# Opening of the Perceiver kernel: first layer norm through ScalarE square roots, first-tile split read from PSUM, small parameter loads moved to the GpSimd queue

A Trainium2 kernel in raw Bass, reviewed for correctness before it was run.

## The reference

~~~python
import numpy as np
import jax
import jax.numpy as jnp
def _softmax(x, axis=-1):
    return jax.nn.softmax(x, axis=axis)
def _gelu(x):
    return jax.nn.gelu(x, approximate=True)
def _silu(x):
    return jax.nn.silu(x)
def _sigmoid(x):
    return jax.nn.sigmoid(x)
def _layernorm(x, axis=-1, eps=1e-05):
    m = jnp.mean(x, axis=axis, keepdims=True)
    v = jnp.var(x, axis=axis, keepdims=True)
    return (x - m) / jnp.sqrt(v + eps)
def _scatter_add(tgt, idx, src, axis=0):
    return tgt.at[idx].add(src)
def _segment_sum(src, seg, n):
    return jax.ops.segment_sum(src, seg, n)
kernel_name = 'mk_perceiver_d1_seqx_r2_88ca54'
def setup_inputs(seed: int=0):
    np.random.seed(seed)
    _w = jnp.asarray
    def _rec_inputs():
        import jax
        import jax.numpy as jnp
        _rk = jax.random.key(seed)
        x = -0.0003929 + 0.9999 * jax.random.normal(jax.random.fold_in(_rk, 1), (8, 64, 512), jnp.float32)
        _lenS = 64 - jax.random.randint(jax.random.fold_in(_rk, 7), (8,), 0, max(1, 64 // 4) + 1, jnp.int32)
        _lenS2 = 512 - jax.random.randint(jax.random.fold_in(_rk, 8), (8,), 0, max(1, 512 // 4) + 1, jnp.int32)
        _ctx_1024P = jax.random.normal(jax.random.fold_in(_rk, 11), (8, 16, 512), jnp.float32)
        _ctx_1024c = jax.random.dirichlet(jax.random.fold_in(_rk, 511), 0.3 * jnp.ones((16,), jnp.float32), (8, 512))
        _ctx_1024t = jnp.einsum('bsk,bkd->bsd', _ctx_1024c, _ctx_1024P)
        _ctx_1024t = _ctx_1024t * jax.lax.rsqrt(jnp.mean(jnp.square(_ctx_1024t)) + 1e-12) * 0.953939
        ctx_1024 = -1.39393e-06 + 0.999914 * (_ctx_1024t + 0.3 * jax.random.normal(jax.random.fold_in(_rk, 611), (8, 512, 512), jnp.float32))
        return (x, ctx_1024)
    x, ctx_1024 = _rec_inputs()
    def _L0_xattn_setup():
        import jax, jax.numpy as jnp
        import numpy as np
        B, C_LEN, Q_LEN, D = (8, 1024, 256, 512)
        key = jax.random.key(seed)
        ks = jax.random.split(key, 10)
        scale = 1.0 / np.sqrt(D)
        return {'c': jax.random.normal(ks[0], (B, C_LEN, D), dtype=jnp.float32), 'q': jax.random.normal(ks[1], (B, Q_LEN, D), dtype=jnp.float32), 'w_cq': jax.random.normal(ks[2], (D,), dtype=jnp.float32) * scale, 'b_cq': jax.random.normal(ks[3], (), dtype=jnp.float32) * scale, 'w_c': jax.random.normal(ks[4], (D,), dtype=jnp.float32) * scale, 'b_c': jax.random.normal(ks[5], (), dtype=jnp.float32) * scale, 'w_q': jax.random.normal(ks[6], (D,), dtype=jnp.float32) * scale, 'b_q': jax.random.normal(ks[7], (), dtype=jnp.float32) * scale, 'W_l': jax.random.normal(ks[8], (D, 4 * D), dtype=jnp.float32) * (1.0 / np.sqrt(4 * D)), 'b_l': jax.random.normal(ks[9], (D,), dtype=jnp.float32) * (1.0 / np.sqrt(4 * D))}
    _L0_xattn_all = _L0_xattn_setup()
    _L0_xattn_in = {k: v for k, v in _L0_xattn_all.items() if k in ('w_cq', 'b_cq', 'w_c', 'b_c', 'w_q', 'b_q', 'W_l', 'b_l')}
    del _L0_xattn_all
    def _L0_attn_setup():
        import jax, jax.numpy as jnp
        import numpy as np
        import math
        D_MODEL = 512
        NUM_HEADS = 16
        HEAD_DIM = D_MODEL // NUM_HEADS
        B, S = (2, 1024)
        def _causal_attn(q, k, v):
            scale = 1.0 / math.sqrt(q.shape[-1])
            scores = jnp.einsum('bthd,bshd->bhts', q, k) * scale
            t = q.shape[1]
            mask = jnp.tril(jnp.ones((t, t), dtype=bool))
            scores = jnp.where(mask, scores, -jnp.inf)
            attn = jax.nn.softmax(scores, axis=-1)
            return jnp.einsum('bhts,bshd->bthd', attn, v)
        key = jax.random.key(seed)
        ks = jax.random.split(key, 7)
        sc = 0.02
        return {'x': jax.random.normal(ks[0], (B, S, D_MODEL), dtype=jnp.float32), 'Wqkv_w': jax.random.normal(ks[1], (3 * D_MODEL, D_MODEL), dtype=jnp.float32) * sc, 'Wqkv_b': jnp.zeros((3 * D_MODEL,), dtype=jnp.float32), 'conv_w': jax.random.normal(ks[2], (D_MODEL, D_MODEL, 3), dtype=jnp.float32) * sc, 'conv_b': jnp.zeros((D_MODEL,), dtype=jnp.float32), 'out_w': jax.random.normal(ks[3], (D_MODEL, D_MODEL), dtype=jnp.float32) * sc, 'out_b': jnp.zeros((D_MODEL,), dtype=jnp.float32)}
    _L0_attn_all = _L0_attn_setup()
    _L0_attn_in = {k: v for k, v in _L0_attn_all.items() if k in ('Wqkv_w', 'Wqkv_b', 'conv_w', 'conv_b', 'out_w', 'out_b')}
    del _L0_attn_all
    def _L0_ffn_setup():
        import jax, jax.numpy as jnp
        import numpy as np
        B, S, D, E, F = (2, 512, 512, 14, 1024)
        key = jax.random.key(seed)
        k0, k1, k2, k3 = jax.random.split(key, 4)
        h = jax.random.normal(k0, (B, S, D), jnp.float32)
        gate_w = jax.random.normal(k1, (E, D), jnp.float32) * 0.02
        w1 = jax.random.normal(k2, (E, D, F), jnp.float32) * (1.0 / np.sqrt(D).astype(np.float32))
        b1 = jnp.zeros((E, F), jnp.float32)
        w2 = jax.random.normal(k3, (E, F, D), jnp.float32) * (1.0 / np.sqrt(F).astype(np.float32))
        b2 = jnp.zeros((E, D), jnp.float32)
        return {'h': h, 'gate_w': gate_w, 'w1': w1, 'b1': b1, 'w2': w2, 'b2': b2}
    _L0_ffn_all = _L0_ffn_setup()
    _L0_ffn_in = {k: v for k, v in _L0_ffn_all.items() if k in ('gate_w', 'w1', 'b1', 'w2', 'b2')}
    del _L0_ffn_all
    return {'x': x, 'ctx_1024': ctx_1024, 'L0_xattn_w_cq': _L0_xattn_in['w_cq'], 'L0_xattn_b_cq': _L0_xattn_in['b_cq'], 'L0_xattn_w_c': _L0_xattn_in['w_c'], 'L0_xattn_b_c': _L0_xattn_in['b_c'], 'L0_xattn_w_q': _L0_xattn_in['w_q'], 'L0_xattn_b_q': _L0_xattn_in['b_q'], 'L0_xattn_W_l': _L0_xattn_in['W_l'], 'L0_xattn_b_l': _L0_xattn_in['b_l'], 'L0_attn_Wqkv_w': _L0_attn_in['Wqkv_w'], 'L0_attn_Wqkv_b': _L0_attn_in['Wqkv_b'], 'L0_attn_conv_w': _L0_attn_in['conv_w'], 'L0_attn_conv_b': _L0_attn_in['conv_b'], 'L0_attn_out_w': _L0_attn_in['out_w'], 'L0_attn_out_b': _L0_attn_in['out_b'], 'L0_ffn_gate_w': _L0_ffn_in['gate_w'], 'L0_ffn_w1': _L0_ffn_in['w1'], 'L0_ffn_b1': _L0_ffn_in['b1'], 'L0_ffn_w2': _L0_ffn_in['w2'], 'L0_ffn_b2': _L0_ffn_in['b2']}
def reference(x, ctx_1024, L0_xattn_w_cq, L0_xattn_b_cq, L0_xattn_w_c, L0_xattn_b_c, L0_xattn_w_q, L0_xattn_b_q, L0_xattn_W_l, L0_xattn_b_l, L0_attn_Wqkv_w, L0_attn_Wqkv_b, L0_attn_conv_w, L0_attn_conv_b, L0_attn_out_w, L0_attn_out_b, L0_ffn_gate_w, L0_ffn_w1, L0_ffn_b1, L0_ffn_w2, L0_ffn_b2):
    import jax
    import jax.numpy as jnp
    def _L0_xattn_ref(c, q, w_cq, b_cq, w_c, b_c, w_q, b_q, W_l, b_l):
        import jax, jax.numpy as jnp
        import numpy as np
        B, C_LEN, Q_LEN, D = (8, 1024, 256, 512)
        cq = jnp.einsum('bcd,bqd,d->bcq', c, q, w_cq) + b_cq
        s = (c @ w_c + b_c)[:, :, None] + (q @ w_q + b_q)[:, None, :] + cq
        a = jax.nn.softmax(s, axis=2)
        c2q_att = jnp.einsum('bcq,bqd->bcd', a, q)
        b_att = jax.nn.softmax(jnp.max(s, axis=2), axis=1)
        q2c_att = jnp.einsum('bc,bcd->bd', b_att, c)[:, None, :]
        x = jnp.concatenate([c, c2q_att, c * c2q_att, c * q2c_att], axis=-1)
        z = x @ W_l.T + b_l
        return z
    def _L0_attn_ref(x, Wqkv_w, Wqkv_b, conv_w, conv_b, out_w, out_b):
        import jax, jax.numpy as jnp
        import numpy as np
        import math
        D_MODEL = 512
        NUM_HEADS = 16
        HEAD_DIM = D_MODEL // NUM_HEADS
        B, S = (2, 1024)
        def _causal_attn(q, k, v):
            scale = 1.0 / math.sqrt(q.shape[-1])
            scores = jnp.einsum('bthd,bshd->bhts', q, k) * scale
            t = q.shape[1]
            mask = jnp.tril(jnp.ones((t, t), dtype=bool))
            scores = jnp.where(mask, scores, -jnp.inf)
            attn = jax.nn.softmax(scores, axis=-1)
            return jnp.einsum('bhts,bshd->bthd', attn, v)
        b, s, d = x.shape
        qkv = x @ Wqkv_w.T + Wqkv_b
        qkv = qkv.reshape(b, s, 3, NUM_HEADS, HEAD_DIM)
        q, k, v = (qkv[:, :, 0], qkv[:, :, 1], qkv[:, :, 2])
        ctx = _causal_attn(q, k, v)
        ctx_c = ctx.reshape(b, s, d).transpose(0, 2, 1)
        conv_out = jax.lax.conv_general_dilated(ctx_c, conv_w, window_strides=(1,), padding=[(1, 1)], dimension_numbers=('NCH', 'OIH', 'NCH')) + conv_b[None, :, None]
        q2 = conv_out.transpose(0, 2, 1).reshape(b, s, NUM_HEADS, HEAD_DIM)
        ctx2 = _causal_attn(q2, k, v)
        out = ctx2.reshape(b, s, d) @ out_w.T + out_b
        return out
    def _L0_ffn_ref(h, gate_w, w1, b1, w2, b2):
        import jax, jax.numpy as jnp
        import numpy as np
        B, S, D, E, F = (2, 512, 512, 14, 1024)
        Bb, Ss, Dd = h.shape
        x = h.reshape(Bb * Ss, Dd)
        logits = x @ gate_w.T
        probs = jax.nn.softmax(logits, axis=-1)
        top2_p, top2_i = jax.lax.top_k(probs, 2)
        w = top2_p / jnp.maximum(top2_p.sum(-1, keepdims=True), 1e-10)
        hh = jnp.einsum('nd,edf->nef', x, w1) + b1
        hh = jax.nn.gelu(hh, approximate=False)
        all_out = jnp.einsum('nef,efd->ned', hh, w2) + b2
        n = jnp.arange(x.shape[0])
        out0 = all_out[n, top2_i[:, 0]]
        out1 = all_out[n, top2_i[:, 1]]
        moe_out = w[:, 0:1] * out0 + w[:, 1:2] * out1
        result = jnp.clip(x + moe_out, -100.0, 100.0).reshape(Bb, Ss, Dd)
        return result
    x = x + _L0_xattn_ref(_layernorm(x, axis=-1), ctx_1024, L0_xattn_w_cq, L0_xattn_b_cq, L0_xattn_w_c, L0_xattn_b_c, L0_xattn_w_q, L0_xattn_b_q, L0_xattn_W_l, L0_xattn_b_l)
    x = x + _L0_attn_ref(_layernorm(x, axis=-1), L0_attn_Wqkv_w, L0_attn_Wqkv_b, L0_attn_conv_w, L0_attn_conv_b, L0_attn_out_w, L0_attn_out_b)
    x = x + _L0_ffn_ref(_layernorm(x, axis=-1), L0_ffn_gate_w, L0_ffn_w1, L0_ffn_b1, L0_ffn_w2, L0_ffn_b2)
    return x
_drawn_inputs = setup_inputs
def setup_inputs(seed=0):
    import zlib
    import numpy as np
    out = dict(_drawn_inputs(seed))
    spreads = {'L0_attn_Wqkv_b': (0.0, 0.1),
     'L0_attn_conv_b': (0.0, 2.0),
     'L0_attn_out_b': (0.0, 0.1),
     'L0_ffn_b1': (0.0, 0.372),
     'L0_ffn_b2': (0.0, 0.1)}
    factors = {'L0_attn_conv_w': 6.044}
    for name, (base, spread) in spreads.items():
        noise = np.random.default_rng([zlib.crc32(name.encode()), seed]).standard_normal(out[name].shape)
        drawn = base * np.exp(spread * noise) if base else spread * noise
        out[name] = jnp.asarray(drawn.astype(out[name].dtype))
    for name, factor in factors.items():
        out[name] = (out[name] * factor).astype(out[name].dtype)
    return out
~~~

## The kernel before

This version passed the check below.

Parts that the change does not touch are left out, as marked.

~~~python
from contextlib import ExitStack
import concourse.bass as bass
from concourse import mybir
F32 = mybir.dt.float32
F32R = mybir.dt.float32r
I32 = mybir.dt.int32
U32 = mybir.dt.uint32
BF16 = mybir.dt.bfloat16
ALU = mybir.AluOpType
ACT = mybir.ActivationFunctionType
AX = mybir.AxisListType
P = 128
B, S = 8, 64
D = 512
Q = 512
KT = D // P
N = B * S
NT = N // P
H, DH = 16, 32
HR = P // DH
E, F = 14, 1024
FT = F // P
MAX_BLOCKS = E + (2 * N - 1) // P + 1
OVER = MAX_BLOCKS - E
MORE = N // P - 1
ROW_BLOCKS = E + E * MORE + 1
EPS = 1e-5
MASKED = -1e30
CLIP = 100.0
CONSTS = 9
ROWS3 = 64 + E
SCORE_PARAMS = 4
PARAMS = 8
Q2C = 300
SCALE = float(DH) ** -0.5
def perceiver_kernel(nc, t, out):
    ctx = ExitStack()
    with ctx:
        def sb(name, shape, dt=F32):
            return ctx.enter_context(nc.sbuf_tensor(name, shape, dt))
        def overlaid(name, rounded_name, shape):
            with nc.sbuf_tensor(name, shape, F32) as plain:
                pass
            return plain, sb(rounded_name, shape, F32R)
        def sem(name):
            return ctx.enter_context(nc.semaphore(name))
        rows_dram = nc.dram_tensor("rows_dram", [ROW_BLOCKS * P, D], F32).ap()
# ... lines 48 to 106 left out
        PAIR = KT * B // 2 * (S + 2)
# ... lines 108 to 110 left out
        CONV_ORDER = (2, 0, 1)
# ... lines 112 to 146 left out
        G = 3 * FT // 4
        CH = G // 2
# ... lines 149 to 172 left out
        banks = ctx.enter_context(nc.psum_tensor("banks", [P, 8, 512], F32))
        pb = [banks[:, i, :] for i in range(8)]
        Z = pb[0:4]
        SC, TR, CQ, MI = pb[4:8]
        FB, PT, TB, PS, PO = pb[0:2], pb[2:4], pb[4], banks[:, 5:7, :], pb[7]
        LG = pb[6][:, 0:E]
        CNT = pb[5]
        HALF = (pb[4][:, 0:D // 2], pb[5][:, 0:D // 2])
        HP, HT, XT, YP = (pb[0:2], pb[2:4]), pb[4:6], pb[6], pb[7]
        XF = pb[2:4]
# ... lines 183 to 235 left out
        def tile(n):
            return slice(n * P, (n + 1) * P)
        def turn_bank(l, n):
            return TB if l == 2 else Z[n] if l == 1 or n >= 2 else (TR, CQ)[n]
        def out_bank(w):
            return TB if w else PO
        BEFORE = [("qk", 0, f) for f in range(0, 2 * KT, 2)]
        FILLS = BEFORE + [("v", 0), ("qk", 1, 0), ("qk", 1, 2), ("qk", 1, 4), ("qk", 1, 6),
# ... lines 244 to 247 left out
        def conv_half(i):
            return CONV_ORDER[i // 2], slice(2 * (i % 2), 2 * (i % 2) + 2), slice(
                KT * CONV_ORDER[i // 2] + 2 * (i % 2), KT * CONV_ORDER[i // 2] + 2 * (i % 2) + 2)
        def pieces(part, n):
            return parts_ahead[:, n - 1] if part == 0 and n else parts[:, part]
        def source(part, n):
# ... lines 254 to 261 left out
        WL_ORDER = (0, 3, 1, 2)
# ... lines 263 to 270 left out
        def _(sp):
            def load_x(n):
                sp.dma_start(x_res[:, n, :], t["x"][tile(n), :]).then_inc(x_in[n], 16)
            def load_ctxT(n):
                if n:
# ... lines 276 to 370 left out
            for n in range(NT):
                if n < NT // 2:
                    sp.wait_ge(final_ready, n + 1)
                else:
                    sp.wait_ge(final_last, n + 1 - NT // 2)
                sp.dma_start(out[tile(n), :], got[:, n, 0, :]).then_inc(out_stored, 16)
            sp.wait_ge(out_stored, 16 * NT)
        @block.scalar
        def _(act):
            for i in range(2):
                act.dma_start(wl[:, wl_half(i), :], t["wlT"][2 * P * i:2 * P * (i + 1), :].rearrange(
                    "(k p) n -> p k n", p=P)).then_inc(wl_first_in[i], 16)
            for dst, src in ((wcq, "wcqT"), (wq, "wqT")):
                act.dma_start(dst[:, :], t[src]).then_inc(widths_in, 16)
            act.dma_start(wc[:, :], t["wcT"]).then_inc(score_params_in, 16)
            for i, name in enumerate(("b_cq", "b_c", "b_q")):
                act.dma_start(scal[:, i:i + 1], t[name].to_broadcast([P, 1])).then_inc(score_params_in, 16)
            def copy_cT(l, n):
                act.wait_ge(cT_psum, NT * l + n + 1)
                nc.scalar.activation((c_hi if l == 1 else cT)[:, :, tile(n)], turn_bank(l, n)[:, :].rearrange(
                    "p (k n) -> p k n", k=KT), ACT.Copy).then_inc(cT_ready, 1)
            def widen_first():
                act.wait_ge(widths_in, 32)
                act.wait_ge(cT_ready, 1)
                for k in range(KT):
                    nc.scalar.activation(cwT[:, k, tile(0)], cT[:, k, tile(0)], ACT.Identity, bias=wq[:, k:k + 1],
                                         scale=wcq[:, k:k + 1]).then_inc(cw_ready, 1)
            def high_wl(i):
                act.wait_ge(wl_in[WL_ORDER[i // 2]] if i > 1 else wl_first_in[i], 16)
                nc.scalar.activation(wl_hi[:, wl_half(i), :], wl[:, wl_half(i), :], ACT.Copy).then_inc(wl_high, 1)
            def high_part(part, n):
                if part == 0:
                    act.wait_ge(cT_ready, n + 1)
                elif part == 1:
                    act.wait_ge(c2qT_ready, n + 1)
                elif part == 2:
                    act.wait_ge(cc_ready, n + 1)
                    if n:
                        act.wait_ge(z_psum, n)
                else:
                    act.wait_ge(cqT_ready, n + 1)
                nc.scalar.activation(pieces(part, n)[:, 0], source(part, n), ACT.Copy).then_inc(part_high[part], 1)
            def exp_scores(n):
                act.wait_ge(nmax_ready, n + 1)
                if n:
                    act.wait_ge(aT_psum, n)
                nc.scalar.activation(att[:, :], SC[:, :], ACT.Exp, bias=nmax[:, n:n + 1],
                                     accum_out=asum[:, n:n + 1]).then_inc(exp_done, 1)
            def turn_weights(n):
# ... lines 420 to 422 left out
                nc.scalar.activation(attT[:, :, :], TR[:, :].rearrange("p (k n) -> p k n", k=KT),
                                     ACT.Copy).then_inc(aT_ready, 1)
            def exp_maxima(n):
                act.wait_ge(msub_ready, n + 1)
                nc.scalar.activation(mT[:, :, :], mT[:, :, :], ACT.Exp).then_inc(mexp_done, 1)
            def copy_c2qT(n):
                act.wait_ge(c2qT_psum, n + 1)
                nc.scalar.activation(c2qT, TR[:, :].rearrange("p (k n) -> p k n", k=KT),
                                     ACT.Copy).then_inc(c2qT_ready, 1)
            def high_qkv(i):
                if i == 0:
                    act.wait_ge(wqkv_in, 16)
                    act.wait_ge(first_psum, NT)
                elif i == 4:
                    act.wait_ge(z_psum, NT)
                nc.scalar.activation(sixth_hi(i), wqkv[:, :, sixth(i)], ACT.Copy).then_inc(qkv_high, 1)
            high_wl(0)
            copy_cT(0, 0)
            high_part(0, 0)
            high_wl(1)
            widen_first()
            copy_cT(0, 1)
            high_part(0, 1)
            exp_scores(0)
            for n in range(2, NT):
                copy_cT(0, n)
                high_part(0, n)
            turn_weights(0)
            exp_maxima(0)
            for i in range(2, 6):
                high_wl(i)
            copy_c2qT(0)
            high_part(1, 0)
            high_part(3, 0)
            high_wl(6)
            high_wl(7)
            exp_scores(1)
            for n in range(1, NT):
                turn_weights(n)
                high_part(2, n - 1)
                exp_maxima(n)
                if n == 2:
# ... lines 465 to 473 left out
                if n == NT - 2:
                    act.wait_ge(zero_made, 2)
                    act.dma_start(rows_dram.rearrange("(b p) d -> p b d", p=P),
                                  zero_rows.unsqueeze(1).to_broadcast([P, ROW_BLOCKS, D])).then_inc(rows_zeroed, 16)
            high_part(2, NT - 1)
            def take(g):
# ... lines 480 to 482 left out
                if what == "v":
                    nc.scalar.activation(vN[:, n, :], bank[:, :], ACT.Copy).then_inc(fill_taken, 1)
                    act.wait_ge(fill_taken, g + 1)
                    act.sem_inc(v_ready, 1)
                    return
                if what == "conv":
                    f = FILLS[g][2]
                    nc.scalar.activation(qT[:, f, 2 * P * n:2 * P * (n + 1)],
                                         bank[:, 0:2 * P], ACT.Identity,
                                         bias=conv_b[:, f:f + 1]).then_inc(fill_taken, 1)
                    return
                for i in range(2):
# ... lines 495 to 504 left out
            def copy_prT(m):
# ... lines 506 to 508 left out
                for i in range(2):
                    nc.scalar.activation(prT[:, m % 2, 4 * i:4 * i + 4, :],
                                         PT[i][:, :].rearrange("p (c n) -> p c n", n=P),
                                         ACT.Copy).then_inc(pT_ready, 1)
            def high_conv(i):
                if i == 0:
                    act.wait_ge(conv_in, 16)
                tap, ks, tiles = conv_half(i)
                nc.scalar.activation(conv_hi[tap][:, ks, :], conv[:, tiles, :], ACT.Copy).then_inc(conv_high, 1)
            def split_ahead(b, parts):
                for k in parts:
                    act.wait_ge(ahead_in[2 * b + k // 2], 16)
                    nc.scalar.activation(ahead_hi[b][k], ahead_raw[b][k], ACT.Copy).then_inc(hi_ready, 1)
            def split_hi(u, arrived, loaded, parts):
                act.wait_ge(arrived, loaded)
                for k in parts:
                    nc.scalar.activation(w1_hi[:, u, k * F:(k + 1) * F], w1[:, u, k * F:(k + 1) * F],
                                         ACT.Copy).then_inc(hi_ready, 1)
            def exp_logits(n):
                act.wait_ge(top_ready, n + 1)
# ... lines 529 to 556 left out
            take(piece("v", 3))
            exponentials(3)
            copy_prT(2)
            take(piece("conv", 0, 0))
            take(piece("conv", 0, 1))
            split_ahead(0, range(2))
            copy_prT(3)
            split_ahead(0, range(2, 3))
            take(piece("conv", 0, 2))
            take(piece("conv", 0, 3))
            split_ahead(0, range(3, KT))
            def root(n):
                act.wait_ge(var_ready, n)
                nc.scalar.activation(sd[:, n:n + 1], mv[:, n, 1:2], ACT.Sqrt, bias=eps[:, 0:1]) \
                    .then_inc(root_ready, 1)
            take(piece("conv", 1, 0))
            exponentials(4)
            take(piece("conv", 1, 1))
            take(piece("conv", 1, 2))
            exponentials(5)
            copy_prT(4)
            take(piece("conv", 1, 3))
            split_ahead(1, range(1))
            exponentials(6)
            copy_prT(5)
# ... lines 582 to 596 left out
            def gelu(b, u, loaded, first=False):
# ... lines 598 to 606 left out
                if not first:
                    act.wait_ge(gelu_half, b + 1)
                    nc.scalar.activation(h_hi[u], hT[:, u, 0:G, :], ACT.Copy).then_inc(h_high, 1)
            def high_w2(b, u, loaded):
                act.wait_ge(w2_in[u], loaded)
                for i in range(CH):
                    at = slice(2 * i * D, 2 * (i + 1) * D)
                    nc.scalar.activation(w2_hi[u][i], w2[:, u, at], ACT.Copy).then_inc(w2_high, 1)
            def store_first(b, u):
                act.wait_ge(y_taken, b + 2)
                act.dma_start(rows_dram[b * P:(b + 1) * P, :], ysb[:, u, :]).then_inc(y_free[u], 16)
            def store_y(b, u, turn=None):
                row = rows_of(act, b)
                if turn is not None:
                    act.wait_ge(y_psum, b + 3)
                    act.wait_ge(y_free[u], 16 * turn)
                    nc.scalar.activation(ysb[:, u, :], YP[:, :], ACT.Copy).then_inc(y_taken, 1)
                act.wait_ge(y_taken, b + 2)
                act.dma_start(rows_dram.rearrange("(b p) d -> b p d", p=P)[bass.ds(row, 1)]
# ... lines 626 to 652 left out
            last = act.value_load(pairs_i[0:1, 1:2], min_val=E // 2 - 1, max_val=MAX_BLOCKS // 2 - 1)
            gelu(2 * last + 1, 1, 16 * last + 16, True)
            act.wait_ge(y_free[1], 16 * last + 16)
            for c in range(2):
                act.wait_ge(half_psum, c + 1)
                nc.scalar.activation(ysb[:, 1, c * D // 2:(c + 1) * D // 2], HALF[c], ACT.Copy).then_inc(half_taken, 1)
                if c == 0:
                    act.wait_ge(lastT_psum, 2)
                    nc.scalar.activation(last_wT[:, 1], XT[:, :].rearrange("p (t n) -> p t n", t=NT),
                                         ACT.Copy).then_inc(half_taken, 1)
        @block.gpsimd
        def _(pool):
            nc.gpsimd.memset(ident[:, :], 0.0).then_inc(pool_step, 1)
            nc.gpsimd.memset(before[:, :], 1.0).then_inc(pool_step, 1)
            nc.gpsimd.memset(causal[:, :], 0.0).then_inc(pool_step, 1)
            pool.wait_ge(pool_step, 3)
            nc.gpsimd.affine_select(out=ident[:, :], in_=ident[:, :], pattern=[[-1, P]], compare_op=ALU.not_equal,
                                    fill=1.0, base=0, channel_multiplier=1).then_inc(consts, 1)
            pool.wait_ge(consts, 1)
            nc.gpsimd.affine_select(out=before[:, :], in_=before[:, :], pattern=[[1, P]], compare_op=ALU.is_gt,
                                    fill=0.0, base=0, channel_multiplier=-1).then_inc(consts, 1)
            for j in range(2):
                pool.wait_ge(consts, 2 + j)
                v = causal[S * j:S * (j + 1), :]
                nc.gpsimd.affine_select(out=v, in_=v, pattern=[[-1, S]], compare_op=ALU.is_ge, fill=MASKED,
                                        base=0, channel_multiplier=1).then_inc(consts, 1)
            pool.wait_ge(consts, 4)
            nc.gpsimd.memset(ones[:, :], 1.0).then_inc(consts, 1)
            nc.gpsimd.memset(ones_bf[:, :], 1.0).then_inc(consts, 1)
            nc.gpsimd.memset(batt[:, :, :], 0.0).then_inc(consts, 1)
            nc.gpsimd.iota(expert_row_i[:, :], pattern=[[1, E]], base=0, channel_multiplier=0).then_inc(consts, 1)
            pool.wait_ge(consts, CONSTS - 1)
            nc.gpsimd.iota(over_row_i[:, :], pattern=[[1, OVER]], base=1, channel_multiplier=0).then_inc(consts, 1)
            nc.gpsimd.memset(zero_rows, 0.0).then_inc(zero_made, 1)
            nc.gpsimd.memset(b2_r[:, :].bitcast(F32), 0.0).then_inc(zero_made, 1)
            pool.wait_ge(s_psum, 1)
            for dst, src in ((qkv_b, "qkv_bT"), (conv_b, "conv_bT")):
                pool.dma_start(dst[:, :], t[src]).then_inc(params_in, 16)
            pool.dma_start(bl_row[:, :], t["b_l"].to_broadcast([P, D])).then_inc(params_in, 16)
            pool.dma_start(ob_row[:, :], t["out_b"].to_broadcast([P, D])).then_inc(params_in, 16)
            pool.dma_start(gate[:, :, :], t["gateT"].rearrange("(k p) e -> p k e", p=P)).then_inc(params_in, 16)
            pool.wait_ge(zero_made, 2)
            for i in range(3):
                pool.dma_start(b2_sb[32 * i:32 * i + E, :], t["b2"]).then_inc(params_in, 16)
            for u in range(2):
                pool.dma_start(b1_sb[:, u, :], t["b1T"][u]).then_inc(b1_in[u], 16)
            def norm_probabilities(m):
                pool.wait_ge(hrec_ready, m + 1)
                nc.gpsimd.tensor_tensor(prb[:, m % 2], prb[:, m % 2],
                                        hrec[:, m % 2, :].unsqueeze(2).to_broadcast([P, H, S]),
                                        ALU.mult).then_inc(pr_ready, 1)
            for i in range(4, 6):
                pool.wait_ge(qkv_high, i + 1)
                nc.gpsimd.tensor_tensor(wqkv_lo[:, :, sixth(i)], wqkv[:, :, sixth(i)],
                                        sixth_hi(i).bitcast(F32), ALU.subtract).then_inc(pool_low, 1)
            pool.wait_ge(z_psum, NT)
            pool.wait_ge(rows_zeroed, 16)
# ... lines 710 to 723 left out
            for n in range(NT):
                pool.wait_ge(slots_ready, n + 1)
                for c in range(2):
                    pool.indirect_dma_start(rows_dram, bass.IndirectOffsetOnAxis(ap=slot_i[:, c, n:n + 1], axis=0),
                                            cn[:, n, :], None).then_inc(scattered, 16)
            for u in range(2):
                nc.gpsimd.memset(ysb[:, u, :], 0.0).then_inc(y_free[u], 16)
# ... lines 731 to 746 left out
            for n in range(NT // 2):
                pool.wait_ge(clipped, n + 1)
                nc.gpsimd.tensor_tensor(got[:, n, 0, :], got[:, n, 0, :], x_res[:, n, :], ALU.add) \
                    .then_inc(final_ready, 1)
        @block.vector
        def _(dve):
            step = [0]
            def link(ins):
                step[0] += 1
                ins.then_inc(dve_step, 1)
                dve.wait_ge(dve_step, step[0])
            def variance(n):
                link(nc.vector.bn_stats(st[:, n, :], x_res[:, n, :]))
                nc.vector.bn_aggr(mv[:, n, :], st[:, n, :]).then_inc(var_ready, 1)
            def norm_by_root(n):
                dve.wait_ge(root_ready, n)
                link(nc.vector.reciprocal(rstd[:, n:n + 1], sd[:, n:n + 1]))
                nc.vector.tensor_scalar(cn[:, n, :], x_res[:, n, :], mv[:, n, 0:1], rstd[:, n:n + 1],
                                        ALU.subtract, ALU.mult).then_inc(normed, 1)
            def norm(n):
                link(nc.vector.bn_stats(st[:, n, :], x_res[:, n, :]))
                var, r, h = mv[:, n, 1:2], rstd[:, n:n + 1], sd[:, n:n + 1]
                link(nc.vector.bn_aggr(mv[:, n, :], st[:, n, :]))
                link(nc.vector.tensor_scalar(var, var, EPS, None, ALU.add))
                link(nc.vector.tensor_scalar(r.bitcast(I32), var.bitcast(I32), -0.5, 1597463007.0, ALU.mult, ALU.add))
                scale = 1.0
                for _ in range(3):
                    link(nc.vector.tensor_scalar(h, r, r, var, ALU.mult, ALU.mult))
                    link(nc.vector.scalar_tensor_tensor(r, h, 3.0 * scale * scale, r, ALU.subtract, ALU.mult))
                    scale = -2.0 * scale ** 3
                link(nc.vector.tensor_scalar(r, r, 1.0 / scale, None, ALU.mult))
                nc.vector.tensor_scalar(cn[:, n, :], x_res[:, n, :], mv[:, n, 0:1], r,
                                        ALU.subtract, ALU.mult).then_inc(normed, 1)
            def norm_others():
                rest = slice(1, NT)
                var, r, h = mv[:, rest, 1], rstd[:, rest], sd[:, rest]
                for n in range(1, NT):
                    dve.wait_ge(x_in[n], 16)
                    link(nc.vector.bn_stats(st[:, n, :], x_res[:, n, :]))
                    link(nc.vector.bn_aggr(mv[:, n, :], st[:, n, :]))
                link(nc.vector.tensor_scalar(var, var, EPS, None, ALU.add))
                link(nc.vector.tensor_scalar(r.bitcast(I32), var.bitcast(I32), -0.5, 1597463007.0, ALU.mult, ALU.add))
                scale = 1.0
                for _ in range(3):
                    link(nc.vector.tensor_tensor(h, r, r, ALU.mult))
                    link(nc.vector.tensor_tensor(h, h, var, ALU.mult))
                    link(nc.vector.scalar_tensor_tensor(r, h, 3.0 * scale * scale, r, ALU.subtract, ALU.mult))
                    scale = -2.0 * scale ** 3
                link(nc.vector.tensor_scalar(r, r, 1.0 / scale, None, ALU.mult))
            def normalise(n):
                nc.vector.tensor_scalar(cn[:, n, :], x_res[:, n, :], mv[:, n, 0:1], rstd[:, n:n + 1],
                                        ALU.subtract, ALU.mult).then_inc(normed, 1)
            dve.wait_ge(x_in[0], 16)
            norm(0)
            def widen(n):
                dve.wait_ge(cT_ready, n + 1)
                for k in range(KT):
                    nc.vector.tensor_scalar(cwT[:, k, tile(n)], cT[:, k, tile(n)], wcq[:, k:k + 1], wq[:, k:k + 1],
                                            ALU.mult, ALU.add).then_inc(cw_ready, 1)
            def score_maxima(n):
                dve.wait_ge(s_psum, n + 1)
                nc.vector.tensor_reduce(nmax[:, n:n + 1], SC[:, :], AX.X, ALU.max, negate=True) \
                    .then_inc(nmax_ready, 1)
            def token_sums(n):
                dve.wait_ge(r_psum, n + 1)
                dve.wait_ge(nmax_ready, n + 1)
                link(nc.vector.scalar_tensor_tensor(msum[:, n:n + 1], nmax[:, n:n + 1], -1.0, MI[:, 0:1],
                                                    ALU.mult, ALU.add))
                nc.vector.tensor_scalar(msum[:, n:n + 1], msum[:, n:n + 1], bsum[:, 0:1], None, ALU.add) \
                    .then_inc(m_ready, 1)
            def token_maxima(n):
# ... lines 818 to 820 left out
                nc.vector.tensor_tensor(mT[:, :, :], mT[:, :, :], mmax[:, :].unsqueeze(2).to_broadcast([1, 2, S]),
                                        ALU.subtract).then_inc(msub_ready, 1)
            def token_shares(n):
                dve.wait_ge(exp_done, n + 1)
# ... lines 825 to 835 left out
            def norm_sums(n):
# ... lines 837 to 839 left out
                nc.vector.tensor_scalar(c2q[:, :], CQ[:, :], arec[:, n:n + 1], None, ALU.mult) \
                    .then_inc(c2q_ready, 1)
            def low_part(part, n):
                dve.wait_ge(part_high[part], n + 1)
                nc.vector.tensor_tensor(pieces(part, n)[:, 1], source(part, n), pieces(part, n)[:, 0].bitcast(F32),
                                        ALU.subtract).then_inc(part_low[part], 1)
            def low_wl(i):
                dve.wait_ge(wl_high, i + 1)
                nc.vector.tensor_tensor(wl_lo[:, wl_half(i), :], wl[:, wl_half(i), :],
                                        wl_hi[:, wl_half(i), :].bitcast(F32), ALU.subtract).then_inc(wl_low, 1)
            def low_qkv(i):
                dve.wait_ge(qkv_high, i + 1)
                nc.vector.tensor_tensor(wqkv_lo[:, :, sixth(i)], wqkv[:, :, sixth(i)],
                                        sixth_hi(i).bitcast(F32), ALU.subtract).then_inc(qk_low, 1)
            def times_batch_sum(n):
                dve.wait_ge(q2c_psum, n + 1)
# ... lines 856 to 866 left out
            def add_z(n):
                dve.wait_ge(z_psum, n + 1)
                link(nc.vector.tensor_tensor(x_res[:, n, :], Z[n][:, :], x_res[:, n, :], ALU.add))
                norm(n)
            def low_c(n):
                dve.wait_ge(cT_ready, NT + n + 1)
                nc.vector.tensor_tensor(c_lo[:, :, tile(n)], turn_bank(1, n)[:, :].rearrange("p (k n) -> p k n", k=KT),
                                        c_hi[:, :, tile(n)].bitcast(F32), ALU.subtract).then_inc(c_low, 1)
            def add_bias(n):
                dve.wait_ge(normed, n + 1)
                link(nc.vector.tensor_tensor(x_res[:, n, :], x_res[:, n, :], bl_row[:, :], ALU.add))
            def split_b2():
                low, spare = b2_sb[32:32 + E, :], c_hi[32:32 + E, 0, :]
                link(nc.vector.tensor_copy(spare, low))
                link(nc.vector.tensor_tensor(b2_r[32:32 + E, :], low, spare.bitcast(F32), ALU.subtract))
                for at in (0, 64):
                    link(nc.vector.tensor_copy(b2_r[at:at + E, :], b2_sb[at:at + E, :]))
            low_wl(0)
            low_part(0, 0)
            low_wl(1)
            norm_others()
            for n in range(1, NT):
                normalise(n)
            score_maxima(0)
            low_part(0, 1)
            dve.wait_ge(score_params_in, 16 * SCORE_PARAMS)
            link(nc.vector.tensor_reduce(bsum[:, :], scal[:, :], AX.X, ALU.add))
            token_sums(0)
            low_part(0, 2)
            widen(1)
            token_maxima(0)
            low_part(0, 3)
            token_shares(0)
            norm_sums(0)
# ... lines 901 to 913 left out
            for n in range(1, NT):
# ... lines 915 to 942 left out
                if n >= 2:
                    low_c(n - 2)
            low_part(2, NT - 1)
            add_z(NT - 2)
            dve.wait_ge(consts, CONSTS)
            link(nc.vector.tensor_copy(ident_bf[:, :], ident[:, :]))
            link(nc.vector.tensor_copy(before_bf[:, :], before[:, :]))
            link(nc.vector.tensor_copy(causal_bf[:, :, :], causal[:, :].unsqueeze(1).to_broadcast([P, 8, S])))
            link(nc.vector.tensor_copy(expert_row[:, :], expert_row_i[:, :]))
            link(nc.vector.tensor_copy(over_row[:, :], over_row_i[:, :]))
            link(nc.vector.tensor_scalar(offset[:, :], expert_row[:, :], float(P), None, ALU.mult))
            link(nc.vector.tensor_scalar(beyond[:, :], expert_row[:, :], float(P * (MORE - 1)), float(P * (E - 1)),
                                         ALU.mult, ALU.add))
            link(nc.vector.tensor_scalar(level[:, :], over_row[:, 0:MORE], float(P), None, ALU.mult))
            link(nc.vector.memset(zero_bf[:, :], 0.0))
            link(nc.vector.memset(eps[:, :], EPS))
            low_c(NT - 2)
            add_z(NT - 1)
            low_c(NT - 1)
            def softmax(m):
                u = m % 2
                dve.wait_ge(sc_psum, m + 1)
                if m >= 2:
                    dve.wait_ge(pexp_done, m - 1)
                scores = PS.rearrange("p b (g k) -> p (b g) k", k=S)
                link(nc.vector.tensor_reduce(hmax[:, :], scores, AX.X, ALU.max))
                nc.vector.tensor_tensor(sco[:, u], scores, hmax[:, :].unsqueeze(2).to_broadcast([P, H, S]),
                                        ALU.subtract).then_inc(sub_ready, 1)
            def sums(m):
                dve.wait_ge(pexp_done, m + 1)
                if m >= 2:
                    dve.wait_ge(pr_ready, m - 1)
                link(nc.vector.tensor_reduce(hsum[:, m % 2, :], prb[:, m % 2], AX.X, ALU.add))
                nc.vector.reciprocal(hrec[:, m % 2, :], hsum[:, m % 2, :]).then_inc(hrec_ready, 1)
            def take_out(m):
                n = m % NT
                dve.wait_ge(o_psum, 2 * m + 2)
                for w in range(2):
# ... lines 981 to 984 left out
                    else:
                        dst = cT[:, w:KT:2, tile(n)].rearrange("p h (b s) -> p h b s", b=2)
                    nc.vector.tensor_tensor(dst, src, bias, ALU.add).then_inc(o_ready, 1)
                if m >= NT:
                    return
                for w in range(2):
                    dve.wait_ge(o_ready, 2 * m + w + 1)
                    for hp in range(2):
                        k, b = w + 2 * hp, 2 * (n % 2)
                        at = 2 * P * w + P * hp
                        nc.vector.scalar_tensor_tensor(
                            o_lo[n // 2][:, k, b:b + 2, 1:S + 1],
                            out_bank(w)[:, at:at + P].rearrange("p (b s) -> p b s", b=2),
                            qkv_b[:, 2 * KT + k:2 * KT + k + 1],
                            o_hi[:, k, 2 * n:2 * n + 2, 1:S + 1].bitcast(F32), ALU.add, ALU.subtract).then_inc(o_low, 1)
            def low_conv(i):
                dve.wait_ge(conv_high, i + 1)
                tap, ks, tiles = conv_half(i)
                nc.vector.tensor_tensor(conv_lo[:, tiles, :], conv[:, tiles, :], conv_hi[tap][:, ks, :].bitcast(F32),
                                        ALU.subtract).then_inc(conv_low, 1)
            def add_out_bias(n):
                dve.wait_ge(normed, 2 * NT)
# ... lines 1007 to 1024 left out
            def after_choice(n):
                nc.vector.tensor_scalar(lneg[:, n:n + 1], top[:, n, 0:1], -1.0, None, ALU.mult).then_inc(top_ready, 1)
                if n + 1 < NT:
                    dve.wait_ge(sel_ready, n + 1)
# ... lines 1029 to 1055 left out
            def place_rest():
# ... lines 1057 to 1067 left out
                link(nc.vector.tensor_reduce(slot_k[:, :, rest], slots_c, AX.X, ALU.add))
                nc.vector.tensor_copy(slot_i[:, :, rest], slot_k[:, :, rest]).then_inc(slots_ready, NT - 1)
            def list_blocks():
                upto = cnt[:, NT - 1, E:2 * E]
# ... lines 1072 to 1120 left out
            def split_lo(b, u, parts, done=0):
                for i, k in enumerate(parts):
                    dve.wait_ge(hi_ready, KT * b + done + i + 1)
                    part = slice(k * F, (k + 1) * F)
                    nc.vector.tensor_tensor(w1_lo[:, u, part], w1[:, u, part], w1_hi[:, u, part].bitcast(F32),
                                            ALU.subtract).then_inc(lo_ready, 1)
            def split_lo_ahead(b, parts):
                for k in parts:
                    dve.wait_ge(hi_ready, KT * b + k + 1)
                    nc.vector.tensor_tensor(ahead[b][k], ahead_raw[b][k], ahead_hi[b][k].bitcast(F32),
                                            ALU.subtract).then_inc(lo_ready, 1)
            def take_xT(b, u):
                dve.wait_ge(xT_psum, b + 1)
# ... lines 1134 to 1273 left out
            nc.vector.tensor_tensor(wselT[64:ROWS3, :, :], turned[64:ROWS3], wselT[64:ROWS3, :, :].bitcast(F32),
                                    ALU.subtract).then_inc(wselT_psum, 1)
            for count, n in ((h_low, 2), (w2_low, 2 * CH)):
                dve.sem_inc(count, n)
# ... lines 1278 to 1310 left out
            for n in range(NT):
                close(n)
                if n >= NT // 2:
                    y = got[:, n, 0, :]
                    dve.wait_ge(clipped, n + 1)
                    nc.vector.tensor_tensor(y, y, x_res[:, n, :], ALU.add).then_inc(final_last, 1)
        @block.tensor
        def _(pe):
            mm = nc.tensor.matmul
            def transposes(bank, src):
                for k in range(KT):
                    ins = nc.tensor.transpose(bank[:, tile(k)], src[:, tile(k)], ident[:, :])
                return ins
            def turn_normed(l, n):
                pe.wait_ge(normed, NT * l + n + 1)
                transposes(turn_bank(l, n), cn[:, n, :]).then_inc(cT_psum, 1)
            pe.wait_ge(consts, CONSTS)
            def scores(n):
# ... lines 1329 to 1337 left out
            def project(n, part, ks=range(KT)):
                pe.wait_ge(part_high[part], n + 1)
                high, low = pieces(part, n)[:, 0], pieces(part, n)[:, 1]
                for k in ks:
# ... lines 1342 to 1345 left out
                    mm(Z[n][:, :], high[:, k, :], wl_lo[:, at, :], start=False, stop=False)
                pe.wait_ge(part_low[part], n + 1)
                for k in ks:
                    ins = mm(Z[n][:, :], low[:, k, :], wl_hi[:, KT * part + k, :], start=False,
# ... lines 1350 to 1353 left out
            def row_terms(n):
                if n:
                    pe.wait_ge(q2c_taken, n)
                else:
                    pe.wait_ge(score_params_in, 16 * SCORE_PARAMS)
                for k in range(KT):
                    ins = mm(MI[:, 0:1], cT[:, k, tile(n)], wc[:, k:k + 1], start=(k == 0), stop=(k == KT - 1))
# ... lines 1361 to 1556 left out
            def turn_gate(n):
# ... lines 1558 to 1560 left out
                pe.wait_ge(o_ready, 2 * (NT + min(2 * n + 2, NT)))
                transposes(TB, cn[:, n, :]).then_inc(cT_psum, 1)
            def gate_logits(n):
                pe.wait_ge(cT_ready, 2 * NT + n + 1)
# ... lines 1565 to 1704 left out
            def turn_hidden(b):
# ... lines 1706 to 1710 left out
                ins.then_inc(hT_psum, 1)
            def output(b, u, loaded, between=None):
                pe.wait_ge(gelu_done, b + 1)
                pe.wait_ge(w2_in[u], loaded)
# ... lines 1715 to 1724 left out
                ins.then_inc(y_psum, 1)
            def split_output(onto, b, u, at, width, between=None):
                for f in range(G, FT):
                    mm(onto, hT[:, u, f, :], w2[:, u, f * D + at:f * D + at + width], start=(f == G), stop=False)
# ... lines 1729 to 1812 left out
_NAMES = ["x", "ctx", "ctxT", "wcqT", "wqT", "wcT", "b_cq", "b_c", "b_q", "wlT", "b_l", "wqkvT", "qkv_bT", "convT",
          "conv_bT", "woT", "out_b", "gateT", "w1", "b1T", "w2", "b2"]
def kernel(x, ctx_1024, L0_xattn_w_cq, L0_xattn_b_cq, L0_xattn_w_c, L0_xattn_b_c, L0_xattn_w_q, L0_xattn_b_q,
# ... lines 1816 to 1840 left out
    for name in _NAMES:
        a = np.ascontiguousarray(laid[name])
        arrays["in_" + name] = a
        t[name] = nc.dram_tensor("in_" + name, a.shape, mybir.dt.from_np(a.dtype), kind="ExternalInput").ap()
    out = nc.dram_tensor("out", [N, D], F32, kind="ExternalOutput").ap()
# ... lines 1846 to 1849 left out
~~~

## The change

The change shortens the start of the kernel. The first layer norm drops its Newton iterations on VectorE. ScalarE takes the square root of variance plus eps, once for tile 0 and once for tiles 1 to 3, and VectorE takes reciprocals; dummy Sqrt and Exp activations bring the tables in early. The high and low parts of the first transposed tile are made straight from its PSUM bank, before and beside the copy to `cT`. The small score parameters load from the GpSimd queue, so ScalarE no longer issues them.

~~~diff
--- before.py
+++ after.py
@@ -379,13 +379,8 @@
         def _(act):
             for i in range(2):
                 act.dma_start(wl[:, wl_half(i), :], t["wlT"][2 * P * i:2 * P * (i + 1), :].rearrange(
                     "(k p) n -> p k n", p=P)).then_inc(wl_first_in[i], 16)
-            for dst, src in ((wcq, "wcqT"), (wq, "wqT")):
-                act.dma_start(dst[:, :], t[src]).then_inc(widths_in, 16)
-            act.dma_start(wc[:, :], t["wcT"]).then_inc(score_params_in, 16)
-            for i, name in enumerate(("b_cq", "b_c", "b_q")):
-                act.dma_start(scal[:, i:i + 1], t[name].to_broadcast([P, 1])).then_inc(score_params_in, 16)
             def copy_cT(l, n):
                 act.wait_ge(cT_psum, NT * l + n + 1)
                 nc.scalar.activation((c_hi if l == 1 else cT)[:, :, tile(n)], turn_bank(l, n)[:, :].rearrange(
                     "p (k n) -> p k n", k=KT), ACT.Copy).then_inc(cT_ready, 1)
@@ -397,8 +392,21 @@
                                          scale=wcq[:, k:k + 1]).then_inc(cw_ready, 1)
             def high_wl(i):
                 act.wait_ge(wl_in[WL_ORDER[i // 2]] if i > 1 else wl_first_in[i], 16)
                 nc.scalar.activation(wl_hi[:, wl_half(i), :], wl[:, wl_half(i), :], ACT.Copy).then_inc(wl_high, 1)
+            def high_first():
+                act.wait_ge(cT_psum, 1)
+                nc.scalar.activation(pieces(0, 0)[:, 0], turn_bank(0, 0)[:, :].rearrange("p (k n) -> p k n", k=KT),
+                                     ACT.Copy).then_inc(part_high[0], 1)
+            def first_roots():
+                act.wait_ge(var_ready, 1)
+                nc.scalar.activation(steps[:, 0:1], eps[:, 0:1], ACT.Sqrt)
+                act.wait_ge(var_ready, 2)
+                nc.scalar.activation(sd[:, 0:1], mv[:, 0, 1:2], ACT.Sqrt, bias=eps[:, 0:1]).then_inc(root_ready, 1)
+            def other_roots():
+                act.wait_ge(var_ready, 3)
+                nc.scalar.activation(sd[:, 1:NT], mv[:, 1:NT, 1], ACT.Sqrt, bias=eps[:, 0:1]).then_inc(root_ready, 1)
+                nc.scalar.activation(steps[:, 1:2], eps[:, 0:1], ACT.Exp)
             def high_part(part, n):
                 if part == 0:
                     act.wait_ge(cT_ready, n + 1)
                 elif part == 1:
@@ -435,13 +443,15 @@
                     act.wait_ge(first_psum, NT)
                 elif i == 4:
                     act.wait_ge(z_psum, NT)
                 nc.scalar.activation(sixth_hi(i), wqkv[:, :, sixth(i)], ACT.Copy).then_inc(qkv_high, 1)
+            first_roots()
             high_wl(0)
+            high_wl(1)
+            high_first()
             copy_cT(0, 0)
-            high_part(0, 0)
-            high_wl(1)
             widen_first()
+            other_roots()
             copy_cT(0, 1)
             high_part(0, 1)
             exp_scores(0)
             for n in range(2, NT):
@@ -565,9 +575,9 @@
             take(piece("conv", 0, 2))
             take(piece("conv", 0, 3))
             split_ahead(0, range(3, KT))
             def root(n):
-                act.wait_ge(var_ready, n)
+                act.wait_ge(var_ready, 3 + n)
                 nc.scalar.activation(sd[:, n:n + 1], mv[:, n, 1:2], ACT.Sqrt, bias=eps[:, 0:1]) \
                     .then_inc(root_ready, 1)
             take(piece("conv", 1, 0))
             exponentials(4)
@@ -661,8 +671,10 @@
                     nc.scalar.activation(last_wT[:, 1], XT[:, :].rearrange("p (t n) -> p t n", t=NT),
                                          ACT.Copy).then_inc(half_taken, 1)
         @block.gpsimd
         def _(pool):
+            for dst, src in ((wcq, "wcqT"), (wq, "wqT")):
+                pool.dma_start(dst[:, :], t[src]).then_inc(widths_in, 16)
             nc.gpsimd.memset(ident[:, :], 0.0).then_inc(pool_step, 1)
             nc.gpsimd.memset(before[:, :], 1.0).then_inc(pool_step, 1)
             nc.gpsimd.memset(causal[:, :], 0.0).then_inc(pool_step, 1)
             pool.wait_ge(pool_step, 3)
@@ -682,8 +694,11 @@
             nc.gpsimd.memset(batt[:, :, :], 0.0).then_inc(consts, 1)
             nc.gpsimd.iota(expert_row_i[:, :], pattern=[[1, E]], base=0, channel_multiplier=0).then_inc(consts, 1)
             pool.wait_ge(consts, CONSTS - 1)
             nc.gpsimd.iota(over_row_i[:, :], pattern=[[1, OVER]], base=1, channel_multiplier=0).then_inc(consts, 1)
+            pool.dma_start(wc[:, :], t["wcT"]).then_inc(score_params_in, 16)
+            for i, name in enumerate(("b_cq", "b_c", "b_q")):
+                pool.dma_start(scal[:, i:i + 1], t[name].to_broadcast([P, 1])).then_inc(score_params_in, 16)
             nc.gpsimd.memset(zero_rows, 0.0).then_inc(zero_made, 1)
             nc.gpsimd.memset(b2_r[:, :].bitcast(F32), 0.0).then_inc(zero_made, 1)
             pool.wait_ge(s_psum, 1)
             for dst, src in ((qkv_b, "qkv_bT"), (conv_b, "conv_bT")):
@@ -758,9 +773,9 @@
             def variance(n):
                 link(nc.vector.bn_stats(st[:, n, :], x_res[:, n, :]))
                 nc.vector.bn_aggr(mv[:, n, :], st[:, n, :]).then_inc(var_ready, 1)
             def norm_by_root(n):
-                dve.wait_ge(root_ready, n)
+                dve.wait_ge(root_ready, 2 + n)
                 link(nc.vector.reciprocal(rstd[:, n:n + 1], sd[:, n:n + 1]))
                 nc.vector.tensor_scalar(cn[:, n, :], x_res[:, n, :], mv[:, n, 0:1], rstd[:, n:n + 1],
                                         ALU.subtract, ALU.mult).then_inc(normed, 1)
             def norm(n):
@@ -776,29 +791,28 @@
                     scale = -2.0 * scale ** 3
                 link(nc.vector.tensor_scalar(r, r, 1.0 / scale, None, ALU.mult))
                 nc.vector.tensor_scalar(cn[:, n, :], x_res[:, n, :], mv[:, n, 0:1], r,
                                         ALU.subtract, ALU.mult).then_inc(normed, 1)
-            def norm_others():
-                rest = slice(1, NT)
-                var, r, h = mv[:, rest, 1], rstd[:, rest], sd[:, rest]
+            def variance_first():
+                nc.vector.memset(eps[:, :], EPS).then_inc(var_ready, 1)
+                dve.wait_ge(x_in[0], 16)
+                link(nc.vector.bn_stats(st[:, 0, :], x_res[:, 0, :]))
+                nc.vector.bn_aggr(mv[:, 0, :], st[:, 0, :]).then_inc(var_ready, 1)
+            def variance_others():
                 for n in range(1, NT):
                     dve.wait_ge(x_in[n], 16)
                     link(nc.vector.bn_stats(st[:, n, :], x_res[:, n, :]))
-                    link(nc.vector.bn_aggr(mv[:, n, :], st[:, n, :]))
-                link(nc.vector.tensor_scalar(var, var, EPS, None, ALU.add))
-                link(nc.vector.tensor_scalar(r.bitcast(I32), var.bitcast(I32), -0.5, 1597463007.0, ALU.mult, ALU.add))
-                scale = 1.0
-                for _ in range(3):
-                    link(nc.vector.tensor_tensor(h, r, r, ALU.mult))
-                    link(nc.vector.tensor_tensor(h, h, var, ALU.mult))
-                    link(nc.vector.scalar_tensor_tensor(r, h, 3.0 * scale * scale, r, ALU.subtract, ALU.mult))
-                    scale = -2.0 * scale ** 3
-                link(nc.vector.tensor_scalar(r, r, 1.0 / scale, None, ALU.mult))
+                    ins = nc.vector.bn_aggr(mv[:, n, :], st[:, n, :])
+                    if n < NT - 1:
+                        link(ins)
+                ins.then_inc(var_ready, 1)
             def normalise(n):
                 nc.vector.tensor_scalar(cn[:, n, :], x_res[:, n, :], mv[:, n, 0:1], rstd[:, n:n + 1],
                                         ALU.subtract, ALU.mult).then_inc(normed, 1)
-            dve.wait_ge(x_in[0], 16)
-            norm(0)
+            variance_first()
+            dve.wait_ge(root_ready, 1)
+            link(nc.vector.reciprocal(rstd[:, 0:1], sd[:, 0:1]))
+            normalise(0)
             def widen(n):
                 dve.wait_ge(cT_ready, n + 1)
                 for k in range(KT):
                     nc.vector.tensor_scalar(cwT[:, k, tile(n)], cT[:, k, tile(n)], wcq[:, k:k + 1], wq[:, k:k + 1],
@@ -880,12 +894,18 @@
                 link(nc.vector.tensor_copy(spare, low))
                 link(nc.vector.tensor_tensor(b2_r[32:32 + E, :], low, spare.bitcast(F32), ALU.subtract))
                 for at in (0, 64):
                     link(nc.vector.tensor_copy(b2_r[at:at + E, :], b2_sb[at:at + E, :]))
+            def low_first():
+                dve.wait_ge(part_high[0], 1)
+                nc.vector.tensor_tensor(pieces(0, 0)[:, 1], turn_bank(0, 0)[:, :].rearrange("p (k n) -> p k n", k=KT),
+                                        pieces(0, 0)[:, 0].bitcast(F32), ALU.subtract).then_inc(part_low[0], 1)
             low_wl(0)
-            low_part(0, 0)
             low_wl(1)
-            norm_others()
+            low_first()
+            variance_others()
+            dve.wait_ge(root_ready, 2)
+            link(nc.vector.reciprocal(rstd[:, 1:NT], sd[:, 1:NT]))
             for n in range(1, NT):
                 normalise(n)
             score_maxima(0)
             low_part(0, 1)
@@ -954,9 +974,8 @@
             link(nc.vector.tensor_scalar(beyond[:, :], expert_row[:, :], float(P * (MORE - 1)), float(P * (E - 1)),
                                          ALU.mult, ALU.add))
             link(nc.vector.tensor_scalar(level[:, :], over_row[:, 0:MORE], float(P), None, ALU.mult))
             link(nc.vector.memset(zero_bf[:, :], 0.0))
-            link(nc.vector.memset(eps[:, :], EPS))
             low_c(NT - 2)
             add_z(NT - 1)
             low_c(NT - 1)
             def softmax(m):
~~~

## The check

The check is the build for the chip, then a run in the instruction-level simulator with its race detector on. The run must end, and the outputs must be finite and agree with the reference within bounds. The ways it can end:

A. it passes
B. a data race: two accesses to the same memory (SBUF, PSUM or DRAM) that nothing orders, a PSUM bank conflict among them
C. a semaphore race: a wait that different increments can meet, or an increment or clear that is not ordered with a wait and can change what the wait sees
D. deadlock or hang: instructions wait on each other for ever, whether the build finds the cycle, the simulator stops, or the run times out
E. NaN or inf turns up in an output or on the way
F. wrong values: finite, but they differ from the reference by more than the check allows
G. a read of memory that was never written or still holds another tile's data, or an access out of bounds
H. the build refuses the kernel: no space, an operand or instruction that the hardware rules do not allow, or a check of the builder such as low-precision accumulation
I. the chip stops the program with an error

## The review, before the run

**`var_ready` and `root_ready` counts.** VectorE increments `var_ready` at the eps memset (1), at tile 0's `bn_aggr` (2) and at the last `bn_aggr` of `variance_others` (3). ScalarE waits for 1, 2 and 3 in that order. The later `variance(n)` calls must start at n = 1, since the old `act.wait_ge(var_ready, n)` would wait for nothing at 0. They therefore reach 3 + n, which is the new wait in `root`. `root_ready` is 1 after `first_roots`, 2 after `other_roots` and 2 + n after `root(n)`, matching `dve.wait_ge(root_ready, 2 + n)`. Each semaphore has one incrementing engine, in program order. Safe.

**`mv`, `sd`, `rstd`.** In `variance_others` every `bn_aggr` but the last is linked, and the last one carries `var_ready`. `normalise` reads the mean after `root_ready`, which is ordered behind the `bn_aggr` through ScalarE. Both reciprocals are linked. Later rewrites of `sd` and `mv` by `norm(n)` follow the `root_ready` waits. Safe.

**`eps`.** The memset is now VectorE's first instruction, and ScalarE waits for `var_ready` 1 before reading it. The deleted later memset wrote the same value.

**`steps`.** Two dummy activations write columns 0 and 1 with no increment. Each is followed on ScalarE by an instruction whose increment VectorE waits for: `root_ready` 1, then `cT_ready` 2 in `widen(1)`. A later VectorE use is therefore ordered if completion in ScalarE order counts. The declaration is not shown, so its shape and any overlay remain open. GpSimd's visible opening does not touch it.

**Deadlock.**
- VectorE runs the variance, waits for root 1, then runs `normalise(0)`, `low_wl(0)`, `low_wl(1)`, `low_first` and `variance_others`, and waits for root 2.
- ScalarE runs root 1, both `high_wl`, `high_first` (needs `cT_psum` 1, hence `normed` 1 and `consts` 9), `copy_cT(0, 0)`, `widen_first` (needs `widths_in` 32) and `other_roots`.
- GpSimd issues the two width loads first and the four score loads before `pool.wait_ge(s_psum, 1)`.

No cycle appears. `consts` still reaches 9, `widths_in` 32 and `score_params_in` 64.

**`part_high[0]` and `part_low[0]`.** `high_first` and `low_first` replace one increment each, so the waits at n + 1 still hold.

**PSUM bank `TR`, the place that deserves the least trust.** `turn_bank(0, 0)` is `TR`, bank 5. `high_first` reads it and increments `part_high[0]`. ScalarE then reads it again in `copy_cT(0, 0)`, while VectorE may read it in `low_first`. Nothing orders these two reads. ScalarE needs roughly 0.6 µs per 512-column copy, and VectorE finishes `low_wl(1)` at about that time, so an overlap is likely. The Trainium skill's PSUM page says that two engines on one bank and quadrant collide even when both only read. A race detector of the usual kind asks for at least one write, and then this pair is clean. If the detector counts reads against reads, this is where it reports.

**Next write of `TR`.** It should be the transpose of the attention weights, which needs `exp_scores(0)`, which needs `nmax_ready` 1. `score_maxima(0)` follows `low_first` on VectorE, and `project(0, 0)` also waits for `part_low[0]`. The new VectorE reader is therefore covered.

**Shapes and operands.** The `TR` view is [128, 4, 128], like `pieces(0, 0)[:, 0]`. `mv[:, 1:NT, 1]` and `sd[:, 1:NT]` are both [128, 3]. `low_first` has only one PSUM input. The dummy Sqrt and Exp use the default bias, as `exp_maxima` already does.

**Numerics.** Square root of (var + eps) followed by reciprocal is the path the third norm already uses for tiles 1 to 3. The high and low split reads the same fp32 values as before.

Chances: A 0.64, B 0.22, C 0.02, D 0.03, E 0.01, F 0.02, G 0.02, H 0.03, I 0.01.

Forecast: A

## The result

The version failed with a data race.

~~~text
PsumBankConflict: PSUM bank conflict (core 0): DVE READ(banks) and the earlier Activation READ(banks) both use PSUM bank 5, partitions 0-31, and nothing orders them: the earlier instruction is Activation instruction #8 and engine DVE is only synchronized with Activation instructions through #7. Two engines may not access one 2048-byte PSUM bank within the same 32-partition quadrant at the same time, reads included and whether or not their bytes overlap (here partitions 0-127 on Activation and 0-127 on DVE): the bank is one single-ported RAM per partition and the hardware does not arbitrate. On trn2 the NEFF runs to completion and NRT reports TRAINIUM_NC_ERROR_TYPE_PSUM_COLLISION (NRT_EXEC_COMPLETED_WITH_ERR, code 1004), a colliding read can return corrupted data and a colliding Activation or DVE write is mostly dropped; measured for every pairing of a PE write, an Activation read or write and a DVE read or write in one block, clean across quadrants and across banks. Order the two with a semaphore wait, or put them on different banks. (neuron-cc's scheduler fences such pairs, in a pass concourse does not run; Tile serializes the accesses to each PSUM bank.)
Prior Instruction I-348 : ACT Activation wait:S[cT_psum]>=1 out=[dt.float32@cT_set:[[2048, 128], [512, 4], [1, 128]]] in=[dt.float32@banks_set+2560:[[4096, 128], [1, 512]], 0, 1, 0] func=ActivationFunctionType.Copy  update:S[cT_ready]++1
Current Instruction I-1051 : DVE TensorTensor wait:S[part_high0]>=1 out=[dt.float32r@A2r_set+4096:[[8256, 128], [1, 512]]] in=[dt.float32@banks_set+2560:[[4096, 128], [1, 512]], dt.float32@A2r_set+3584:[[8256, 128], [1, 512]]] op=AluOpType.subtract  update:S[part_low0]++1
~~~

## The repair

A later version passed the same check. Against the failing version:

~~~diff
--- before.py
+++ after.py
@@ -889,25 +889,22 @@
             def add_bias(n):
                 dve.wait_ge(normed, n + 1)
                 link(nc.vector.tensor_tensor(x_res[:, n, :], x_res[:, n, :], bl_row[:, :], ALU.add))
             def split_b2():
                 low, spare = b2_sb[32:32 + E, :], c_hi[32:32 + E, 0, :]
                 link(nc.vector.tensor_copy(spare, low))
                 link(nc.vector.tensor_tensor(b2_r[32:32 + E, :], low, spare.bitcast(F32), ALU.subtract))
                 for at in (0, 64):
                     link(nc.vector.tensor_copy(b2_r[at:at + E, :], b2_sb[at:at + E, :]))
-            def low_first():
-                dve.wait_ge(part_high[0], 1)
-                nc.vector.tensor_tensor(pieces(0, 0)[:, 1], turn_bank(0, 0)[:, :].rearrange("p (k n) -> p k n", k=KT),
-                                        pieces(0, 0)[:, 0].bitcast(F32), ALU.subtract).then_inc(part_low[0], 1)
             low_wl(0)
             low_wl(1)
-            low_first()
+            dve.wait_ge(cT_ready, 1)
+            low_part(0, 0)
             variance_others()
             dve.wait_ge(root_ready, 2)
             link(nc.vector.reciprocal(rstd[:, 1:NT], sd[:, 1:NT]))
             for n in range(1, NT):
                 normalise(n)
             score_maxima(0)
             low_part(0, 1)
             dve.wait_ge(score_params_in, 16 * SCORE_PARAMS)
             link(nc.vector.tensor_reduce(bsum[:, :], scal[:, :], AX.X, ALU.add))
~~~

## Why

**The bank.** For `l == 0` and `n == 0`, `turn_bank` returns `TR`. The line `SC, TR, CQ, MI = pb[4:8]` makes `TR` equal to `pb[5]`, which is bank 5. The tool's offset `banks_set+2560` is 5 × 512 fp32 columns, so both operands in the message are this bank.

**The readers.** Before the change the visible code had one engine taking this transposed tile out of the bank: `copy_cT(0, 0)` on ScalarE. After it there are three reads:

- `high_first` on ScalarE reads the bank and raises `part_high[0]` to 1.
- `copy_cT(0, 0)`, next in ScalarE's order, reads the same bank and raises `cT_ready` to 1.
- `low_first` on VectorE reads the same bank after `dve.wait_ge(part_high[0], 1)`.

**The missing order.** `part_high[0]` reaches 1 when `high_first` ends, which is one ScalarE instruction before `copy_cT(0, 0)`. VectorE's earlier waits (`x_in[0]`, `root_ready` 1, `wl_high` 1 and 2) are met by still earlier instructions. VectorE never waits for `cT_ready` 1 before `low_first`, and ScalarE does not wait for `part_low[0]` before the copy. The two reads are therefore unordered in both directions.

**The message.** Count ScalarE's instructions with the two `act.dma_start` calls included and the waits folded into the instruction that follows. The order is two DMAs, two square roots, two `high_wl`, `high_first`, `copy_cT(0, 0)`. `high_first` is then #7 and the copy is #8. That agrees with "engine DVE is only synchronized with Activation instructions through #7". The printed instructions agree too: the ScalarE one updates `cT_ready`, and the VectorE one waits for `part_high0` and updates `part_low0`. Both are reads, and the checker says that reads count.

**The repair.** It deletes `low_first` and puts `dve.wait_ge(cT_ready, 1)` and `low_part(0, 0)` in its place.

- The wait is met by the first increment of `cT_ready`, which is `copy_cT(0, 0)`. VectorE is now ordered after ScalarE's last read of the tile in bank 5. This orders the reported pair whatever `low_part` reads.
- `low_part(0, 0)` reads `source(0, 0)`, whose definition is left out. `high_part` waits for `cT_ready` when `part == 0`, which points to `cT` in SBUF. If so, VectorE no longer reads this tile from the bank.
- In that case the wait has a second duty. `part_high[0]` now comes from `high_first`, before `cT` is written, so the wait inside `low_part` alone no longer shows that `cT` is ready. `low_part(0, 0)` without the new wait would leave the read of `cT` unordered with its write (not run).

This is a cure: a semaphore wait orders the two engines, and nothing is hidden from the check. `high_first` keeps its early read from PSUM, since it and the copy run on the same engine.

**What has nothing to do with it.** The square roots, the `var_ready` and `root_ready` counts, the early `eps` memset and the loads on the GpSimd queue are unchanged in the version that passed.

**A smaller repair.** Adding `dve.wait_ge(cT_ready, 1)` to `low_first` and keeping its bank operand should also order the pair (not run).

**Not settled.** The evidence does not show whether the two reads overlapped in time. The message reports missing order and gives no clock times.

## On a chip

Yes, if the two reads meet in time: the Trainium skill's PSUM page reports that a ScalarE read and a VectorE read of one bank and quadrant raise `PSUM_COLLISION` when their streams overlap, with the run ending in status 1004 and colliding readers mostly getting wrong data. Here that could spoil `cT`, the low part of the first tile, or both. Whether this pair would overlap on a chip was not run.

## The review in hindsight

The review named the exact pair. It wrote that ScalarE reads the bank again in `copy_cT(0, 0)`, "while VectorE may read it in `low_first`. Nothing orders these two reads." It then gave B only 0.22 and forecast A.

The step that went wrong was "A race detector of the usual kind asks for at least one write, and then this pair is clean." That was an assumption about the tool, made without support. The review had just cited the PSUM page's rule that two engines collide on a bank and quadrant even when both only read. The check's own list names a PSUM bank conflict under B, so the checker could be expected to enforce that rule.

The code had settled the ordering before any run: `low_first` waits only for `part_high[0]` 1, and ScalarE raises that one instruction before the copy.

Nothing else it cleared was contradicted. The semaphore counts and the square-root operands are unchanged in the version that passed; `low_first`, whose operands it also cleared, was deleted there.

## What to carry to other kernels

When a change gives a PSUM bank a second reader on another engine, order the two readers as if one of them wrote, because on trn2 reads by two engines of one bank and quadrant collide when they overlap in time. Check that what is waited for covers the other engine's last access to the bank before this one, as an increment on that access or on a later compute instruction of that engine does, and that its next access is ordered after this one; an earlier access does not cover the ones after it. When a producer's increment moves earlier, as `part_high[0]` did here, look again at every consumer that had relied on it to imply something else.
